# A change to a kernel

A Trainium2 kernel in raw Bass. Each change is traced through the code before it is run; then its result is given, and at the end why.

## The inputs

The reference program's inputs, by name, type and shape:

~~~text
L0_attn_x: float32 [16, 256, 128]
L0_attn_Wk: float32 [128, 128]
L0_attn_Wq: float32 [128, 128]
L0_attn_Wv: float32 [128, 128]
L0_ffn_gate_w: float32 [64, 128]
L0_ffn_gate_bias: float32 [64]
L0_ffn_eg_w: float32 [64, 64, 128]
L0_ffn_eu_w: float32 [64, 64, 128]
L0_ffn_ed_w: float32 [64, 128, 64]
L0_ffn_sg_w: float32 [128, 128]
L0_ffn_su_w: float32 [128, 128]
L0_ffn_sd_w: float32 [128, 128]
L0_c: float32 [16, 128]
L0_wmod: float32 [128, 768]
~~~

## The kernel

This version passes the check below. Parts that the changes do not touch are left out, as marked.

~~~python
from contextlib import ExitStack
# ... lines 2 to 7 stand in the diff
AX_X = mybir.AxisListType.X
P = 128
BATCH, SEQ, D = 16, 256, 128
TOKENS = BATCH * SEQ
CT = 512
NC_ = TOKENS // CT
TPC = CT // P
BPC = CT // SEQ
E, INTER, GROUPS, TOPG, TOPK = 64, 64, 8, 4, 6
# ... lines 17 to 24 stand in the diff
EPS = 1e-5
BIG = 1e30
def build(nc, x, cT, wmod, wqT, wkT, wv, gate_wT, gate_bias, w_gu, w_down, comb_dram, out):
    with ExitStack() as ctx:
        def sb(name, shape, dt=F32):
            return ctx.enter_context(nc.sbuf_tensor(name, shape, dt))
        def sem(name):
            return ctx.enter_context(nc.semaphore(name))
# ... lines 33 to 43 stand in the diff
        cT_sb = sb("cT_sb", [P, BATCH])
        silu_c = sb("silu_c", [P, BATCH])
        mod_tmp = sb("mod_tmp", [P, 2, D])
        wmod_sb = sb("wmod_sb", [P, NMOD * D])
        wqT_sb = sb("wqT_sb", [P, D])
        wkT_sb = sb("wkT_sb", [P, D])
        wv_sb = sb("wv_sb", [P, D])
        wqk = sb("wqk", [P, D])
        gate_sb = sb("gate_sb", [P, E])
        bias_sb = sb("bias_sb", [P, E])
        modT = sb("modT", [P, NMOD, BATCH])
        ga_row = sb("ga_row", [BATCH, D])
        ga_all = sb("ga_all", [P, BATCH, D])
        x_all = sb("x_all", [P, TPC * NC_, D])
# ... lines 58 to 61 left out
        xn = [sb(f"xn{n}", [P, TPC, D]) for n in (1, 2)]
        hT = sb("hT", [P, CT])
        gT = sb("gT", [P, CT])
        v_sb = sb("v_sb", [P, TPC, D])
        neg_max = sb("neg_max", [P, TPC])
        sums = sb("sums", [P, TPC])
# ... lines 68 to 74 stand in the diff
        grp_gt = sb("grp_gt", [P, TPC, GROUPS])
        grp_eq = sb("grp_eq", [P, TPC, GROUPS])
        grp_run = sb("grp_run", [P, TPC, GROUPS])
        masked = sb("masked", [P, TPC, E])
        top = sb("top", [P, TPC, 8])
        top_gt = sb("top_gt", [P, TPC, 8])
        cnt = sb("cnt", [P, TPC])
        e_gt = sb("e_gt", [P, TPC, E])
# ... lines 83 to 109 stand in the diff
        x_in = [sem(f"x_in{c}") for c in range(NC_)]
        consts_done = sem("consts_done")
# ... lines 112 to 137 left out
        h2T_done = sem("h2T_done")
        logit_mm = sem("logit_mm")
# ... lines 140 to 142 left out
        combT_done = sem("combT_done")
        act_max_done = sem("act_max_done")
        act_done = sem("act_done")
# ... lines 146 to 168 stand in the diff
        gate_ps = [bank[0], bank[2]]
# ... lines 170 to 179 stand in the diff
        def _(sp):
            for dst, src in ((cT_sb[:], cT), (wqT_sb[:], wqT), (wkT_sb[:], wkT), (wmod_sb[:], wmod),
                             (wv_sb[:], wv), (gate_sb[:], gate_wT),
                             (bias_sb[:], gate_bias.partition_broadcast(P))):
# ... lines 184 to 230 stand in the diff
            def link(ins):
                n[0] += 1
                ins.then_inc(pool_step, 1)
                pool.wait_ge(pool_step, n[0])
            link(nc.gpsimd.memset(ident[:], 0.0))
            link(nc.gpsimd.memset(causal[:], 0.0))
            link(nc.gpsimd.memset(tri[:], 1.0))
            nc.gpsimd.affine_select(out=ident[:], in_=ident[:], compare_op=ALU.not_equal, fill=1.0,
                                    base=0, pattern=[[-1, P]], channel_multiplier=1).then_inc(consts_done, 1)
# ... lines 240 to 274 stand in the diff
            nc.scalar.activation(silu_c[:], cT_sb[:], ACT.Exp, scale=-1.0).then_inc(expc_done, 1)
            act_e.wait_ge(mod_mm, 1)
            nc.scalar.activation(wqk[:], bank[0][:, 0:D], ACT.Copy, scale=float(D) ** -0.5).then_inc(wqk_ready, 1)
            for n in range(BATCH // 4):
                act_e.wait_ge(gab_mm, n + 1)
                nc.scalar.copy(ga_all[:, 4 * n:4 * n + 4, :].rearrange("p b d -> p (b d)"),
                               bank[3 + n][:]).then_inc(gab_ready, 1)
            def modulate(dst, k, src, shift, scale, c, done):
                for q in range(BPC):
                    b = BPC * c + q
                    w = slice(SEQ * q, SEQ * (q + 1))
                    ins = nc.scalar.activation(dst[:, w], src[:, w], ACT.Identity,
                                               bias=modT[:, shift, b:b + 1], scale=modT[:, scale, b:b + 1])
                ins.then_inc(done, 1)
            def attend_a(c):
                act_e.wait_ge(xnT_done[0], c + 1)
                wait(act_e, s_mm, BPC * c)
                if c == 0:
                    act_e.wait_ge(mod_ready, 1)
                modulate(hT, 0, bank[0], SA, CA, c, hT_done)
                act_e.wait_ge(g_mm, c + 1)
                nc.scalar.copy(gT[:], bank[1][:]).then_inc(gT_done, 1)
            def attend_b(c):
                for q in range(BPC):
                    act_e.wait_ge(max_done, BPC * c + q + 1)
                    wait(act_e, pT_mm, BPC * (c - 1) + q + 1)
                    wait(act_e, x2_done, c)
                    for r, w in enumerate((slice(0, P), slice(P, SW))):
                        ins = nc.scalar.activation(probs[:, q, w], bank[3 + q][:, w], ACT.Exp,
# ... lines 304 to 306 left out
                for q in range(BPC):
                    act_e.wait_ge(pT_mm, BPC * c + q + 1)
                    wait(act_e, o_mm, c)
# ... lines 310 to 316 stand in the diff
                nc.scalar.activation(score[:].rearrange("p t e -> p (t e)"), bank[6][:, 0:TPC * E], ACT.Exp,
# ... lines 318 to 375 stand in the diff
                nc.tensor.matmul(bank[1][:, k * BATCH:(k + 1) * BATCH], wmod_sb[:, k * D:(k + 1) * D],
                                 silu_c[:], start=True, stop=True)
            nc.tensor.matmul(bank[2][0:BATCH, 0:D], silu_c[:], wmod_sb[:, GA * D:(GA + 1) * D],
                             start=True, stop=True).then_inc(mod_mm, 1)
            pe.wait_ge(mod_ready, 1)
            for b in range(BATCH):
                ins = nc.tensor.matmul(bank[3 + b // 4][:, (b % 4) * D:(b % 4 + 1) * D],
                                       ident[0:BATCH, b:b + 1].broadcast_to([BATCH, P]), ga_row[:],
# ... lines 384 to 388 left out
            def transposes(k, dst, c):
                pe.wait_ge(xn_done[k], c + 1)
                for t in range(TPC):
                    ins = nc.tensor.transpose(dst[:, t * P:(t + 1) * P], xn[k][:, t, :], ident[:])
                ins.then_inc(xnT_done[k], 1)
            def attend_a(c):
                wait(pe, pT_done, BPC * c - 1)
                transposes(0, bank[0], c)
            def attend_b(c):
                wait(pe, pT_done, BPC * c)
                pe.wait_ge(hT_done, c + 1)
                nc.tensor.matmul(bank[1][:], wqk[:], hT[:], start=True, stop=True).then_inc(g_mm, 1)
                wait(pe, x2_done, c)
# ... lines 402 to 405 left out
            def attend_c(c):
                pe.wait_ge(gT_done, c + 1)
                for q in range(BPC):
                    wait(pe, probs_done, BPC * (c - 1) + q + 1)
# ... lines 410 to 418 left out
            def attend_d(c):
                for q in range(BPC):
                    pe.wait_ge(probs_done, BPC * c + q + 1)
                    for r in range(3):
                        ins = nc.tensor.transpose(bank[q][:, r * P:(r + 1) * P], probs[:, q, r * P:(r + 1) * P],
                                                  ident[:])
                    ins.then_inc(pT_mm, 1)
                pe.wait_ge(v_done, c + 1)
                for q in range(BPC):
                    pe.wait_ge(pT_done, BPC * c + q + 1)
                    o = bank[2]
                    at = 2 * q * D
                    nc.tensor.matmul(o[:, at:at + D], probsT[:, q, 0:P], v_sb[:, 2 * q, :], start=True, stop=True)
                    nc.tensor.matmul(o[:, at + D:at + 2 * D], probsT[:, q, P:2 * P], v_sb[:, 2 * q, :],
                                     start=True, stop=False)
                    ins = nc.tensor.matmul(o[:, at + D:at + 2 * D], probsT[:, q, 2 * P:SW], v_sb[:, 2 * q + 1, :],
                                           start=False, stop=True)
                ins.then_inc(o_mm, 1)
            def route_a(c):
                wait(pe, h2T_done, c)
                transposes(1, bank[5], c)
            def route_b(c):
# ... lines 441 to 456 stand in the diff
                if c >= 1:
                    route_a(c - 1)
                if c < NC_:
                    attend_b(c)
                if c >= 1:
                    route_b(c - 1)
# ... lines 463 to 542 stand in the diff
            n = [0]
            def link(ins):
                n[0] += 1
                ins.then_inc(dve_step, 1)
# ... lines 547 to 556 stand in the diff
            link(v.tensor_scalar(silu_c[:], silu_c[:], 1.0, None, ALU.add))
            link(v.reciprocal(silu_c[:], silu_c[:]))
            v.tensor_tensor(silu_c[:], silu_c[:], cT_sb[:], ALU.mult).then_inc(siluc_done, 1)
            dve.wait_ge(mod_mm, 2)
            link(v.tensor_copy(modT[:].rearrange("p k b -> p (k b)"), bank[1][:, 0:NMOD * BATCH]))
            for k in (CA, CB):
                v.tensor_scalar(modT[:, k, :], modT[:, k, :], 1.0, None, ALU.add)
            link(v.tensor_copy(ga_row[:], bank[2][0:BATCH, 0:D]))
            for g, w in ((modT[:, GB, :], BATCH), (ga_row[:], D)):
                m = mod_tmp[0:g.shape[0], :, 0:w]
                link(v.tensor_scalar(m[:, 0, :], g, 0.0, None, ALU.is_ge))
                link(v.scalar_tensor_tensor(out=m[:, 0, :], in0=g, scalar=0.25, in1=m[:, 0, :],
                                            op0=ALU.max, op1=ALU.mult))
                link(v.tensor_scalar(m[:, 1, :], g, 0.0, None, ALU.is_lt))
                link(v.scalar_tensor_tensor(out=m[:, 1, :], in0=g, scalar=-0.25, in1=m[:, 1, :],
                                            op0=ALU.min, op1=ALU.mult))
                link(v.tensor_tensor(g, m[:, 0, :], m[:, 1, :], ALU.add))
            dve.sem_inc(mod_ready, 1)
            def moments(k, c):
# ... lines 576 to 583 left out
                v.tensor_scalar(veps[k][:], mv[k][:, :, 1], EPS, None, ALU.add).then_inc(var_done[k], 1)
            def normalise(k, c):
                dve.wait_ge(rstd_done[k], c + 1)
                wait(dve, xnT_done[k], c)
# ... lines 588 to 591 left out
            def gated_values(c):
# ... lines 593 to 595 left out
                wait(dve, o_mm, c)
# ... lines 597 to 602 left out
            def maxima(c):
                wait(dve, probs_done, BPC * c)
                for q in range(BPC):
                    dve.wait_ge(s_mm, BPC * c + q + 1)
# ... lines 607 to 610 left out
            def residual(c):
                dve.wait_ge(probs_done, BPC * (c + 1))
# ... lines 613 to 619 left out
                dve.sem_inc(x2_done, 1)
# ... lines 621 to 631 left out
            def routing(c):
# ... lines 633 to 641 left out
                pick(grp[:], seg_g[:], grp_top[:, :, TOPG - 1:TOPG], grp_top[:], top_gt[:], grp_gt[:], grp_eq[:],
                     grp_run[:], TOPG, GROUPS)
                link(v.tensor_tensor(masked[:].rearrange("p t (g e) -> p (t g) e", g=GROUPS),
                                     score[:].rearrange("p t (g e) -> p (t g) e", g=GROUPS),
                                     grp_gt[:].rearrange("p t g -> p (t g)").unsqueeze(2)
                                     .broadcast_to([P, TPC * GROUPS, GE]), ALU.mult))
                for t in range(TPC):
                    ins = v.max(top[:, t, :], masked[:, t, :])
                link(ins)
                pick(masked[:], seg_e[:], top[:, :, TOPK - 1:TOPK], top[:], top_gt[:], e_gt[:], e_eq[:],
                     e_run[:], TOPK, E)
                v.tensor_tensor(masked[:], masked[:], e_gt[:], ALU.mult)
                link(v.tensor_reduce(wsum[:], top[:, :, 0:TOPK], AX_X, ALU.add))
# ... lines 655 to 665 stand in the diff
                if c >= 1:
# ... lines 667 to 674 left out
                if c >= 1:
# ... lines 676 to 738 stand in the diff
    import concourse.bacc as bacc
# ... lines 740 to 748 stand in the diff
        "wmod": a["wmod"],
# ... lines 750 to 754 left out
        "w_gu": np.concatenate([gates, ups], axis=1).transpose(0, 2, 1),
        "w_down": downs.transpose(0, 2, 1),
    }
    arrays = {k: np.ascontiguousarray(v) for k, v in arrays.items()}
# ... lines 759 to 765 stand in the diff
    return r.results[0][_OUT]
~~~

## The check

Each version is built for the chip and then run in the instruction-level simulator with its race detector on. The run must end, and the outputs must be finite and agree with the reference within bounds. A version can fail by a data race, a semaphore race, a deadlock, NaN or inf, wrong values, a read of memory that it has not written, or a refusal by the build. The simulator fills memory that was never written with NaN and refuses most reads of bytes that still belong to an earlier tile.

## Change 1, to the kernel above

~~~diff
--- before.py
+++ after.py
@@ -2,6 +2,7 @@
 import concourse.bass as bass
 from concourse import mybir
 F32 = mybir.dt.float32
+F32R = mybir.dt.float32r
 I32 = mybir.dt.int32
 ALU = mybir.AluOpType
 ACT = mybir.ActivationFunctionType
@@ -17,8 +18,8 @@
 GE = E // GROUPS
 NSH = 2
 EA = E + NSH
-QUAD = 4
-LIST = -(-EA // QUAD) * QUAD
+LIST = E + 2
+MAX_LOOPS = (LIST - 2) // 4
 NMOD = 6
 SA, CA, GA, SB, CB, GB = range(NMOD)
 SW = P + SEQ
@@ -33,11 +34,12 @@
         bank = [ctx.enter_context(nc.psum_tensor(f"bank{i}", [P, 512], F32)) for i in range(8)]
         ident = sb("ident", [P, P])
         causal = sb("causal", [P, P])
-        tri = sb("tri", [EA, EA])
+        tri = sb("tri", [E, E])
         place_no = sb("place_no", [P, LIST])
         expert_no = sb("expert_no", [P, 1])
         ones = sb("ones", [P, 1])
-        quad_start = sb("quad_start", [1, LIST // QUAD])
+        loop_start = sb("loop_start", [1, MAX_LOOPS])
+        zeros = sb("zeros", [P, TOKENS // P])
         seg_e = sb("seg_e", [P, TPC, E])
         seg_g = sb("seg_g", [P, TPC, GROUPS])
         half_neg = sb("half_neg", [P, TPC])
@@ -68,7 +70,9 @@
         rsum = sb("rsum", [P, TPC])
         probs = sb("probs", [P, BPC, SW])
         probsT = sb("probsT", [P, BPC, SW])
-        h2T = sb("h2T", [P, TOKENS])
+        h2T = sb("h2T", [P, CT])
+        h2_hi = sb("h2_hi", [P, TOKENS], F32R)
+        h2_lo = sb("h2_lo", [P, TOKENS], F32R)
         score = sb("score", [P, TPC, E])
         grp = sb("grp", [P, TPC, GROUPS])
         grp_top = sb("grp_top", [P, TPC, 8])
@@ -83,27 +87,27 @@
         e_eq = sb("e_eq", [P, TPC, E])
         e_run = sb("e_run", [P, TPC, E])
         wsum = sb("wsum", [P, TPC])
-        comb = sb("comb", [P, TPC, EA])
-        combT = sb("combT", [EA, NC_, CT])
-        act_max = sb("act_max", [EA, NC_])
-        act = sb("act", [EA, NC_])
-        pos = sb("pos", [EA, NC_])
-        onehot = sb("onehot", [EA, NC_, LIST])
-        comb_list = sb("comb_list", [LIST, 2, CT])
-        lists = sb("lists", [1, NC_ * LIST], I32)
-        before = sb("before", [1, NC_, LIST // QUAD])
-        n_iter = sb("n_iter", [1, NC_])
-        zero8 = sb("zero8", [1, NC_])
-        iter_f = sb("iter_f", [1, NC_ + 1])
-        iter_at = sb("iter_at", [1, NC_ + 1], I32)
-        iter_last = sb("iter_last", [1, NC_], I32)
-        gu = [sb(f"gu_{u}", [P, 2, 2 * INTER]) for u in "ab"]
-        wd = [sb(f"wd_{u}", [P, D]) for u in "ab"]
-        comb_b = [sb(f"comb_{u}", [P, CT]) for u in "ab"]
-        silu = [sb(f"silu_{u}", [P, CT]) for u in "ab"]
-        act_g = [sb(f"weighted_{u}", [P, CT]) for u in "ab"]
-        act_h = [sb(f"hidden_{u}", [P, CT]) for u in "ab"]
-        zeros = sb("zeros", [P, P])
+        comb = sb("comb", [P, TPC, E])
+        combT = sb("combT", [E, 2, CT])
+        act_max = sb("act_max", [E, NC_])
+        act_any = sb("act_any", [E, 1])
+        act = sb("act", [E, 1])
+        pos = sb("pos", [E, 1])
+        onehot = sb("onehot", [E, LIST])
+        lists = sb("lists", [1, LIST], I32)
+        before = sb("before", [1, MAX_LOOPS])
+        n_act = sb("n_act", [1, 1])
+        n_loops = sb("n_loops", [1, 1])
+        ends = sb("ends", [1, 2], I32)
+        gu_raw = sb("gu_raw", [P, 2, 2 * INTER])
+        gu_hi = [sb(f"gu_hi{u}", [P, 2, 2 * INTER], F32R) for u in range(2)]
+        gu_lo = [sb(f"gu_lo{u}", [P, 2, 2 * INTER], F32R) for u in range(2)]
+        wd = [sb(f"wd{u}", [P, D]) for u in range(2)]
+        comb_b = [sb(f"comb_b{u}", [P, TOKENS]) for u in range(2)]
+        silu = [sb(f"silu{n}", [P, CT]) for n in range(2)]
+        weighted = [sb(f"weighted{n}", [P, CT]) for n in range(2)]
+        hidden = [sb(f"hidden{n}", [P, CT]) for n in range(2)]
+        acc = sb("acc", [P, TOKENS])
         yT = [sb(f"yT{n}", [P, CT]) for n in range(2)]
         y = [sb(f"y{n}", [P, TPC, D]) for n in range(2)]
         weights_in = sem("weights_in")
@@ -146,23 +150,23 @@
         pos_mm = sem("pos_mm")
         onehot_done = sem("onehot_done")
         list_mm = sem("list_mm")
-        comb_list_mm = sem("comb_list_mm")
-        comb_list_done = sem("comb_list_done")
+        h2_split = sem("h2_split")
         comb_out = [sem(f"comb_out{n}") for n in range(2)]
         tables_done = sem("tables_done")
-        gu_in = [sem(f"gu_in_{u}") for u in "ab"]
-        wd_in = [sem(f"wd_in_{u}") for u in "ab"]
-        comb_in = [sem(f"comb_in_{u}") for u in "ab"]
-        gate_mm = [sem(f"gate_mm_{u}") for u in "ab"]
-        up_mm = [sem(f"up_mm_{u}") for u in "ab"]
-        silu_done = [sem(f"silu_done_{u}") for u in "ab"]
-        weighted_done = [sem(f"weighted_done_{u}") for u in "ab"]
-        hidden_done = [sem(f"hidden_done_{u}") for u in "ab"]
-        down_mm = [sem(f"down_mm_{u}") for u in "ab"]
-        y_mm = [sem(f"y_mm{n}") for n in range(2)]
-        yT_done = [sem(f"yT_done{n}") for n in range(2)]
-        yT_mm = [sem(f"yT_mm{n}") for n in range(2)]
-        y_done = [sem(f"y_done{n}") for n in range(2)]
+        gu_in = sem("gu_in")
+        gu_split = sem("gu_split")
+        wd_in = [sem(f"wd_in{u}") for u in range(2)]
+        comb_in = [[sem(f"comb_in{u}_{h}") for h in range(2)] for u in range(2)]
+        gate_mm = sem("gate_mm")
+        up_mm = sem("up_mm")
+        silu_done = sem("silu_done")
+        weighted_done = sem("weighted_done")
+        hidden_done = sem("hidden_done")
+        down_mm = sem("down_mm")
+        acc_done = sem("acc_done")
+        yT_done = sem("yT_done")
+        yT_mm = sem("yT_mm")
+        y_done = sem("y_done")
         y_out = [sem(f"y_out{n}") for n in range(2)]
         x_v = x.rearrange("b (s p) d -> p (b s) d", p=P)
         out_v = out.rearrange("b (s p) d -> p (b s) d", p=P)
@@ -170,10 +174,14 @@
         up_ps = [bank[1], bank[3]]
         out_ps = [bank[4], bank[5]]
         t_ps = [bank[6], bank[7]]
+        def steps(at, c):
+            return at + (NC_ + c + 1)
+        def chunk_cols(c):
+            return slice(CT * c, CT * (c + 1))
         def tiles(c):
             return slice(TPC * c, TPC * (c + 1))
         def wait(eng, s, n):
-            if n > 0:
+            if not isinstance(n, int) or n > 0:
                 eng.wait_ge(s, n)
         block = ctx.enter_context(nc.Block())
         @block.sync
@@ -184,47 +192,48 @@
                 sp.dma_start(dst, src).then_inc(weights_in, 16)
             for c in range(NC_):
                 sp.dma_start(x_all[:, tiles(c), :], x_v[:, tiles(c), :]).then_inc(x_in[c], 16)
+            for k in range(NSH):
+                sp.dma_start(gu_raw[:, :, INTER * k:INTER * (k + 1)],
+                             w_gu[E + k].rearrange("p (h n) -> p h n", h=2)).then_inc(gu_in, 16)
+                sp.dma_start(wd[0][INTER * k:INTER * (k + 1), :], w_down[E + k]).then_inc(wd_in[0], 16)
+            sp.wait_ge(consts_done, 7)
+            sp.dma_start(comb_dram[E:E + 1, :].rearrange("o (p f) -> (o p) f", p=P), zeros[:]).then_inc(comb_out[0], 16)
             for c in range(NC_):
-                sp.wait_ge(comb_list_done, c + 1)
-                sp.dma_start(comb_dram[c * LIST:(c + 1) * LIST, :],
-                             comb_list[:, c % 2, :]).then_inc(comb_out[c % 2], 16)
+                sp.wait_ge(combT_done, c + 1)
+                sp.dma_start(comb_dram[0:E, chunk_cols(c)], combT[:, c % 2, :]).then_inc(comb_out[c % 2], 16)
             sp.wait_ge(tables_done, 1)
-            for half in range(2):
-                sp.wait_ge(comb_out[half], 16 * NC_ // 2)
-            def load_quads(c, lo, hi):
-                with sp.Fori(lo, hi) as i:
-                    at = nc.s_assert_within(sp.snap(c * LIST + (i - lo) * QUAD), 0, NC_ * LIST - QUAD, skip_runtime_bounds_check_because="a chunk has at most LIST places")
-                    for u in range(2):
-                        sp.wait_ge(up_mm[u], i)
-                        who = [sp.value_load(lists[0:1, bass.ds(at + 2 * u + k, 1)], min_val=0, max_val=EA - 1)
-                               for k in range(2)]
-                        for k in range(2):
-                            sp.dma_start(gu[u][:, :, INTER * k:INTER * (k + 1)],
-                                         w_gu[bass.ds(who[k], 1)].rearrange("e p (h n) -> (e p) h n", h=2)
-                                         ).then_inc(gu_in[u], 16)
-                        sp.wait_ge(down_mm[u], i)
+            for n in range(2):
+                sp.wait_ge(comb_out[n], 16 * (NC_ // 2 + 1 - n))
+            def load_pass(q, u):
+                who = [sp.value_load(lists[0:1, bass.ds(2 * q + k, 1)], min_val=0, max_val=E)
+                       for k in range(2)]
+                sp.wait_ge(gu_split, q * NC_ + NC_)
+                for k in range(2):
+                    sp.dma_start(gu_raw[:, :, INTER * k:INTER * (k + 1)],
+                                 w_gu[bass.ds(who[k], 1)].rearrange("e p (h n) -> (e p) h n", h=2)
+                                 ).then_inc(gu_in, 16)
+                sp.wait_ge(down_mm, q * NC_)
+                for h in range(2):
+                    w = slice(TOKENS // 2 * h, TOKENS // 2 * (h + 1))
+                    for k in range(2):
+                        sp.dma_start(comb_b[u][INTER * k:INTER * (k + 1), w],
+                                     comb_dram[bass.ds(who[k], 1), w].broadcast_to([INTER, TOKENS // 2])
+                                     ).then_inc(comb_in[u][h], 16)
+                    if h == 0:
                         for k in range(2):
                             sp.dma_start(wd[u][INTER * k:INTER * (k + 1), :],
                                          w_down[bass.ds(who[k], 1)].rearrange("e p n -> (e p) n")
                                          ).then_inc(wd_in[u], 16)
-            def load_chunk(c):
-                lo = sp.value_load(iter_at[0:1, bass.ds(c, 1)], min_val=1, max_val=NC_ * LIST)
-                hi = sp.value_load(iter_at[0:1, bass.ds(c + 1, 1)], min_val=1, max_val=NC_ * LIST)
-                load_quads(c, lo, hi)
-            def store_chunk(n1, par):
-                sp.wait_ge(y_done[par], n1 + 1)
-                sp.dma_start(out_v[:, bass.ds(2 * TPC * n1 + TPC * (par - 2), TPC), :], y[par][:]
-                             ).then_inc(y_out[par], 16)
-            for par in range(2):
-                load_chunk(par)
-            with sp.Fori(1, NC_ // 2) as n:
-                for par in range(2):
-                    load_chunk(2 * n + par)
-                    store_chunk(n, par)
-            for par in range(2):
-                store_chunk(NC_ // 2, par)
-            for par in range(2):
-                sp.wait_ge(y_out[par], 16 * NC_ // 2)
+            last = sp.value_load(ends[0:1, 0:1], min_val=2, max_val=2 * MAX_LOOPS)
+            with sp.Fori(0, last, 2) as q:
+                load_pass(q, 1)
+                load_pass(q + 1, 0)
+            load_pass(last, 1)
+            for c in range(NC_):
+                sp.wait_ge(y_done, c + 1)
+                sp.dma_start(out_v[:, tiles(c), :], y[c % 2][:]).then_inc(y_out[c % 2], 16)
+            for n in range(2):
+                sp.wait_ge(y_out[n], 16 * NC_ // 2)
         @block.gpsimd
         def _(pool):
             n = [0]
@@ -240,35 +249,42 @@
             nc.gpsimd.affine_select(out=causal[:], in_=causal[:], compare_op=ALU.is_ge, fill=-BIG,
                                     base=0, pattern=[[-1, P]], channel_multiplier=1).then_inc(consts_done, 1)
             nc.gpsimd.affine_select(out=tri[:], in_=tri[:], compare_op=ALU.is_gt, fill=0.0,
-                                    base=0, pattern=[[1, EA]], channel_multiplier=-1).then_inc(consts_done, 1)
+                                    base=0, pattern=[[1, E]], channel_multiplier=-1).then_inc(consts_done, 1)
             nc.gpsimd.iota(place_no[:], pattern=[[1, LIST]], base=0, channel_multiplier=0,
                            allow_small_or_imprecise_dtypes=True).then_inc(consts_done, 1)
-            nc.gpsimd.iota(expert_no[:], pattern=[[0, 1]], base=0, channel_multiplier=1,
+            nc.gpsimd.iota(expert_no[:], pattern=[[0, 1]], base=-E, channel_multiplier=1,
                            allow_small_or_imprecise_dtypes=True).then_inc(consts_done, 1)
-            nc.gpsimd.iota(quad_start[:], pattern=[[QUAD, LIST // QUAD]], base=0, channel_multiplier=0,
+            nc.gpsimd.iota(loop_start[:], pattern=[[4, MAX_LOOPS]], base=2, channel_multiplier=0,
                            allow_small_or_imprecise_dtypes=True).then_inc(consts_done, 1)
+            nc.gpsimd.memset(zeros[:], 0.0).then_inc(consts_done, 1)
             link(nc.gpsimd.memset(half_neg[:], -0.5))
             def deviation(k, c):
                 pool.wait_ge(var_done[k], c + 1)
                 nc.gpsimd.tensor_tensor(rstd[k][:], veps[k][:], half_neg[:], ALU.pow).then_inc(rstd_done[k], 1)
+            def split_rows(c):
+                pool.wait_ge(h2T_done, c + 1)
+                link(nc.gpsimd.tensor_copy(h2_hi[:, chunk_cols(c)], h2T[:]))
+                nc.gpsimd.tensor_tensor(h2_lo[:, chunk_cols(c)], h2T[:], h2_hi[:, chunk_cols(c)],
+                                        ALU.subtract).then_inc(h2_split, 1)
             for c in range(NC_ + 1):
                 if c < NC_:
                     deviation(0, c)
                 if c >= 1:
                     deviation(1, c - 1)
+                    split_rows(c - 1)
+            def weight_pass(at, u):
+                for c in range(NC_):
+                    if c % (NC_ // 2) == 0:
+                        pool.wait_ge(comb_in[u][c // (NC_ // 2)], at * 2 + (16 + 16 * u))
+                    pool.wait_ge(silu_done, steps(at, c))
+                    nc.gpsimd.tensor_tensor(weighted[c % 2][:], silu[c % 2][:], comb_b[u][:, chunk_cols(c)],
+                                            ALU.mult).then_inc(weighted_done, 1)
             pool.wait_ge(tables_done, 1)
-            for u in range(2):
-                nc.gpsimd.memset(act_g[u][:, 0:1], 0.0).then_inc(weighted_done[u], 1)
-            with pool.Fori(0, NC_) as c:
-                lo = pool.value_load(iter_at[0:1, bass.ds(c, 1)], min_val=1, max_val=NC_ * LIST)
-                hi = pool.value_load(iter_at[0:1, bass.ds(c + 1, 1)], min_val=1, max_val=NC_ * LIST)
-                with pool.Fori(lo, hi) as i:
-                    for u in range(2):
-                        pool.wait_ge(silu_done[u], i + 1)
-                        pool.wait_ge(comb_in[u], i * 32)
-                        pool.wait_ge(hidden_done[u], i)
-                        nc.gpsimd.tensor_tensor(act_g[u][:], silu[u][:], comb_b[u][:],
-                                                ALU.mult).then_inc(weighted_done[u], 1)
+            last = pool.value_load(ends[0:1, 1:2], min_val=2 * NC_, max_val=2 * MAX_LOOPS * NC_)
+            with pool.Fori(0, last, 2 * NC_) as at:
+                weight_pass(at, 1)
+                weight_pass(at + NC_, 0)
+            weight_pass(last, 1)
         @block.scalar
         def _(act_e):
             act_e.wait_ge(weights_in, 16 * 7)
@@ -310,7 +326,9 @@
                     nc.scalar.copy(probsT[:, q, :], bank[q][:, 0:SW]).then_inc(pT_done, 1)
             def route_a(c):
                 act_e.wait_ge(xnT_done[1], c + 1)
-                modulate(h2T[:, c * CT:(c + 1) * CT], 1, bank[5], SB, CB, c, h2T_done)
+                wait(act_e, logit_mm, c)
+                wait(act_e, h2_split, c)
+                modulate(h2T, 1, bank[5], SB, CB, c, h2T_done)
             def route_b(c):
                 act_e.wait_ge(logit_mm, c + 1)
                 wait(act_e, comb_done, c)
@@ -318,58 +336,50 @@
                                      scale=-1.0).then_inc(logit_exp, 1)
             def route_c(c):
                 act_e.wait_ge(combT_mm, c + 1)
-                nc.scalar.copy(combT[:, c, :], bank[7][0:EA, :]).then_inc(combT_done, 1)
+                if c >= 2:
+                    act_e.wait_ge(comb_out[c % 2], 16 * (c // 2 + 1 - c % 2))
+                    act_e.wait_ge(act_max_done, c - 1)
+                nc.scalar.copy(combT[:, c % 2, :], bank[7][0:E, :]).then_inc(combT_done, 1)
+            def silu_step(at, c):
+                act_e.wait_ge(gate_mm, steps(at, c))
+                nc.scalar.activation(silu[c % 2][:], gate_ps[c % 2][:], ACT.Silu).then_inc(silu_done, 1)
+            def gated_sums(at, c):
+                act_e.wait_ge(acc_done, steps(at, c))
+                wait(act_e, yT_mm, c - 1)
+                for q in range(BPC):
+                    w = slice(SEQ * q, SEQ * (q + 1))
+                    ins = nc.scalar.activation(yT[c % 2][:, w], acc[:, CT * c + SEQ * q:CT * c + SEQ * (q + 1)],
+                                               ACT.Identity, scale=modT[:, GB, BPC * c + q:BPC * c + q + 1])
+                ins.then_inc(yT_done, 1)
             for c in range(NC_ + 1):
                 if c < NC_:
                     attend_a(c)
                 if c >= 1:
                     route_a(c - 1)
                     route_b(c - 1)
+                if c == NC_:
+                    silu_step(-NC_, 0)
+                    silu_step(-NC_, 1)
                 if c < NC_:
                     attend_b(c)
                 if c >= 1:
                     route_c(c - 1)
-            for c in range(NC_):
-                act_e.wait_ge(comb_list_mm, c + 1)
-                wait(act_e, comb_out[c % 2], 16 * (c // 2))
-                nc.scalar.copy(comb_list[:, c % 2, :], bank[c % 2][0:LIST, :]).then_inc(comb_list_done, 1)
+            for c in range(2, NC_):
+                silu_step(-NC_, c)
             act_e.wait_ge(tables_done, 1)
-            for half in range(2):
-                act_e.wait_ge(comb_out[half], 16 * NC_ // 2)
-            for u in range(2):
-                nc.scalar.activation(silu[u][:, 0:1], ones[:], ACT.Silu).then_inc(silu_done[u], 1)
-            for par in range(2):
-                nc.scalar.copy(yT[par][:, 0:1], ones[:]).then_inc(yT_done[par], 1)
-            def chunk(n, par):
-                c = 2 * n + par
-                lo = act_e.value_load(iter_at[0:1, bass.ds(c, 1)], min_val=1, max_val=NC_ * LIST)
-                hi = act_e.value_load(iter_at[0:1, bass.ds(c + 1, 1)], min_val=1, max_val=NC_ * LIST)
-                with act_e.Fori(lo, hi) as i:
-                    at = nc.s_assert_within(act_e.snap(c * LIST + (i - lo) * QUAD), 0, NC_ * LIST - QUAD, skip_runtime_bounds_check_because="a chunk has at most LIST places")
-                    for u in range(2):
-                        act_e.wait_ge(weighted_done[u], i)
-                        for k in range(2):
-                            act_e.dma_start(comb_b[u][INTER * k:INTER * (k + 1), :],
-                                            comb_dram[bass.ds(at + 2 * u + k, 1), :].broadcast_to([INTER, CT])
-                                            ).then_inc(comb_in[u], 16)
-                    for u in range(2):
-                        act_e.wait_ge(gate_mm[u], i + 1)
-                        act_e.wait_ge(weighted_done[u], i)
-                        nc.scalar.activation(silu[u][:], gate_ps[u][:], ACT.Silu).then_inc(silu_done[u], 1)
-                act_e.wait_ge(y_mm[par], n + 1)
-                act_e.wait_ge(yT_mm[par], n + 1)
-                for q in range(BPC):
-                    w = slice(SEQ * q, SEQ * (q + 1))
-                    ins = nc.scalar.activation(yT[par][:, w], out_ps[par][:, w], ACT.Identity,
-                                               scale=modT[:, GB, bass.ds(c * BPC + q, 1)])
-                ins.then_inc(yT_done[par], 1)
-            with act_e.Fori(0, NC_ // 2) as n:
-                chunk(n, 0)
-                chunk(n, 1)
+            last = act_e.value_load(ends[0:1, 1:2], min_val=2 * NC_, max_val=2 * MAX_LOOPS * NC_)
+            with act_e.Fori(0, last, 2 * NC_) as at:
+                for c in range(2 * NC_):
+                    silu_step(at, c)
+            for c in range(NC_ + 2):
+                if c < NC_:
+                    silu_step(last, c)
+                if c >= 2:
+                    gated_sums(last, c - 2)
         @block.tensor
         def _(pe):
             pe.wait_ge(weights_in, 16 * 7)
-            pe.wait_ge(consts_done, 6)
+            pe.wait_ge(consts_done, 7)
             nc.tensor.matmul(bank[0][:, 0:D], wqT_sb[:], wkT_sb[:], start=True, stop=True).then_inc(mod_mm, 1)
             pe.wait_ge(siluc_done, 1)
             for k in range(NMOD):
@@ -441,16 +451,45 @@
                 pe.wait_ge(h2T_done, c + 1)
                 wait(pe, logit_exp, c)
                 for t in range(TPC):
-                    at = c * CT + t * P
-                    ins = nc.tensor.matmul(bank[6][:, t * E:(t + 1) * E], h2T[:, at:at + P], gate_sb[:],
+                    ins = nc.tensor.matmul(bank[6][:, t * E:(t + 1) * E], h2T[:, t * P:(t + 1) * P], gate_sb[:],
                                            start=True, stop=True)
                 ins.then_inc(logit_mm, 1)
             def route_c(c):
                 pe.wait_ge(comb_done, c + 1)
                 wait(pe, combT_done, c)
                 for t in range(TPC):
-                    ins = nc.tensor.transpose(bank[7][0:EA, t * P:(t + 1) * P], comb[:, t, :], ident[:])
+                    ins = nc.tensor.transpose(bank[7][0:E, t * P:(t + 1) * P], comb[:, t, :], ident[:])
                 ins.then_inc(combT_mm, 1)
+            def gate_up(at, u, c):
+                if c == 0:
+                    pe.wait_ge(gu_split, at + 2 * NC_)
+                if isinstance(at, int):
+                    pe.wait_ge(h2_split, c + 1)
+                hi, lo = h2_hi[:, chunk_cols(c)], h2_lo[:, chunk_cols(c)]
+                for half, dst, done in ((0, gate_ps[c % 2], gate_mm), (1, up_ps[c % 2], up_mm)):
+                    nc.tensor.matmul(dst[:], gu_lo[u][:, half, :], hi, start=True, stop=False)
+                    nc.tensor.matmul(dst[:], gu_hi[u][:, half, :], lo, start=False, stop=False)
+                    nc.tensor.matmul(dst[:], gu_hi[u][:, half, :], hi, start=False, stop=True).then_inc(done, 1)
+            def down(at, u, c):
+                if c == 0:
+                    pe.wait_ge(wd_in[u], at * 2 + (16 + 32 - 16 * u))
+                if c < 0:
+                    u = 1 - u
+                wait(pe, acc_done, steps(at, c - 2))
+                pe.wait_ge(hidden_done, steps(at, c))
+                nc.tensor.matmul(out_ps[c % 2][:], wd[u][:], hidden[c % 2][:], start=True,
+                                 stop=True).then_inc(down_mm, 1)
+            def expert_pass(at, u):
+                for c in range(NC_):
+                    gate_up(at, u, c)
+                    down(at, u, c - 1)
+            def transpose_out(c):
+                pe.wait_ge(yT_done, c + 1)
+                wait(pe, y_done, c - 1)
+                for t in range(TPC):
+                    ins = nc.tensor.transpose(t_ps[c % 2][:, t * P:(t + 1) * P], yT[c % 2][:, t * P:(t + 1) * P],
+                                              ident[:])
+                ins.then_inc(yT_mm, 1)
             for c in range(NC_ + 1):
                 if c < NC_:
                     attend_a(c)
@@ -463,80 +502,36 @@
                 if c < NC_:
                     attend_c(c)
                     attend_d(c)
-                if c >= 1:
+                if c >= 1 and c < NC_:
                     route_c(c - 1)
+            gate_up(-NC_, 0, 0)
+            gate_up(-NC_, 0, 1)
+            route_c(NC_ - 1)
+            down(-NC_, 0, 0)
+            gate_up(-NC_, 0, 2)
             pe.wait_ge(act_done, 1)
-            nc.tensor.matmul(bank[5][0:EA, 0:NC_], tri[:], act[:], start=True, stop=True)
-            nc.tensor.matmul(bank[6][0:1, 0:NC_], ones[0:EA, :], act[:], start=True, stop=True).then_inc(pos_mm, 1)
+            nc.tensor.matmul(bank[6][0:E, 0:1], tri[:], act[:], start=True, stop=True)
+            nc.tensor.matmul(bank[6][0:1, 2:3], ones[0:E, :], act[:], start=True, stop=True).then_inc(pos_mm, 1)
+            down(-NC_, 0, 1)
+            gate_up(-NC_, 0, 3)
             pe.wait_ge(onehot_done, 1)
-            for c in range(NC_):
-                nc.tensor.matmul(bank[3 + c // 4][0:1, (c % 4) * LIST:(c % 4 + 1) * LIST], expert_no[0:EA, :],
-                                 onehot[:, c, :], start=True, stop=True).then_inc(list_mm, 1)
-            for c in range(NC_):
-                wait(pe, comb_list_done, c - 1)
-                nc.tensor.matmul(bank[c % 2][0:LIST, :], onehot[:, c, :], combT[:, c, :],
-                                 start=True, stop=True).then_inc(comb_list_mm, 1)
-            pe.wait_ge(comb_list_done, NC_)
+            nc.tensor.matmul(bank[7][0:1, 0:LIST], expert_no[0:E, :], onehot[:], start=True,
+                             stop=True).then_inc(list_mm, 1)
+            for c in range(4, NC_):
+                down(-NC_, 0, c - 1)
+                gate_up(-NC_, 0, c)
             pe.wait_ge(tables_done, 1)
-            for u in range(2):
-                for s in (gate_mm[u], up_mm[u], down_mm[u]):
-                    pe.sem_inc(s, 1)
-            for par in range(2):
-                pe.sem_inc(yT_mm[par], 1)
-            def gate_up(u, i, c):
-                xs = h2T[:, bass.ds(c * CT, CT)]
-                pe.wait_ge(gu_in[u], i * 32)
-                pe.wait_ge(silu_done[u], i)
-                nc.tensor.matmul(gate_ps[u][:], gu[u][:, 0, :], xs, start=True,
-                                 stop=True).then_inc(gate_mm[u], 1)
-                pe.wait_ge(hidden_done[u], i)
-                nc.tensor.matmul(up_ps[u][:], gu[u][:, 1, :], xs, start=True,
-                                 stop=True).then_inc(up_mm[u], 1)
-            def down(u, i, par, last=False):
-                pe.wait_ge(wd_in[u], i * 32)
-                pe.wait_ge(hidden_done[u], i + 1)
-                nc.tensor.matmul(out_ps[par][:], wd[u][:], act_h[u][:], start=False, stop=last,
-                                 skip_group_check=True).then_inc(down_mm[u], 1)
-            def transpose_out(n1, par):
-                pe.wait_ge(yT_done[par], n1 + 1)
-                pe.wait_ge(y_done[par], n1)
-                for t in range(TPC):
-                    ins = nc.tensor.transpose(t_ps[par][:, t * P:(t + 1) * P], yT[par][:, t * P:(t + 1) * P],
-                                              ident[:])
-                ins.then_inc(yT_mm[par], 1)
-            def chunk(n, par, has_next=True, out_before=True):
-                c = 2 * n + par
-                lo = pe.value_load(iter_at[0:1, bass.ds(c, 1)], min_val=1, max_val=NC_ * LIST)
-                last = pe.value_load(iter_last[0:1, bass.ds(c, 1)], min_val=2, max_val=NC_ * LIST)
-                pe.wait_ge(yT_done[par], n + 1)
-                nc.tensor.matmul(out_ps[par][:], zeros[:], h2T[:, 0:CT], start=True, stop=False,
-                                 skip_group_check=True)
-                with pe.Fori(lo, last) as i:
-                    gate_up(1, i, c)
-                    down(0, i, par)
-                    gate_up(0, i + 1, c)
-                    down(1, i, par)
-                gate_up(1, last, c)
-                down(0, last, par)
-                if has_next:
-                    gate_up(0, last + 1, c + 1)
-                pe.wait_ge(wd_in[1], last * 32)
-                pe.wait_ge(hidden_done[1], last + 1)
-                nc.tensor.matmul(out_ps[par][:], wd[1][:], act_h[1][:], start=False, stop=True,
-                                 skip_group_check=True).then_inc(down_mm[1], 1)
-                pe.wait_ge(down_mm[1], last + 1)
-                pe.sem_inc(y_mm[par], 1)
-                if out_before:
-                    transpose_out(n + par, 1 - par)
-            gate_up(0, 1, 0)
-            chunk(0, 0, out_before=False)
-            chunk(0, 1)
-            with pe.Fori(1, NC_ // 2 - 1) as n:
-                chunk(n, 0)
-                chunk(n, 1)
-            chunk(NC_ // 2 - 1, 0)
-            chunk(NC_ // 2 - 1, 1, has_next=False)
-            transpose_out(NC_ // 2, 1)
+            last = pe.value_load(ends[0:1, 1:2], min_val=2 * NC_, max_val=2 * MAX_LOOPS * NC_)
+            with pe.Fori(0, last, 2 * NC_) as at:
+                expert_pass(at, 1)
+                expert_pass(at + NC_, 0)
+            for c in range(NC_ + 3):
+                if c < NC_:
+                    gate_up(last, 1, c)
+                if c >= 3:
+                    transpose_out(c - 3)
+                if c <= NC_:
+                    down(last, 1, c - 1)
         @block.vector
         def _(dve):
             v = nc.vector
@@ -547,10 +542,7 @@
                 dve.wait_ge(dve_step, n[0])
             link(v.memset(ones[:], 1.0))
             v.memset(seg_e[:], 1.0)
-            v.memset(seg_g[:], 1.0)
-            v.memset(zeros[:], 0.0)
-            v.memset(zero8[:], 0.0)
-            link(v.memset(comb[:], 1.0))
+            link(v.memset(seg_g[:], 1.0))
             v.memset(seg_e[:, :, 0:1], 0.0)
             link(v.memset(seg_g[:, :, 0:1], 0.0))
             dve.wait_ge(expc_done, 1)
@@ -655,11 +647,46 @@
                 link(v.tensor_scalar(wsum[:], wsum[:], 1e-8, None, ALU.add))
                 link(v.reciprocal(wsum[:], wsum[:]))
                 wait(dve, combT_mm, c)
-                v.tensor_tensor(comb[:, :, NSH:EA], masked[:], wsum[:].unsqueeze(2).broadcast_to([P, TPC, E]),
+                v.tensor_tensor(comb[:], masked[:], wsum[:].unsqueeze(2).broadcast_to([P, TPC, E]),
                                 ALU.mult).then_inc(comb_done, 1)
             def activity(c):
                 dve.wait_ge(combT_done, c + 1)
-                v.tensor_reduce(act_max[:, c:c + 1], combT[:, c, :], AX_X, ALU.max).then_inc(act_max_done, 1)
+                v.tensor_reduce(act_max[:, c:c + 1], combT[:, c % 2, :], AX_X, ALU.max).then_inc(act_max_done, 1)
+            def split_weights(at, u):
+                dve.wait_ge(gu_in, at * 4 + 96)
+                link(v.tensor_copy(gu_hi[u][:], gu_raw[:]))
+                v.tensor_tensor(gu_lo[u][:], gu_raw[:], gu_hi[u][:], ALU.subtract).then_inc(gu_split, NC_)
+            def hidden_step(at, c):
+                if isinstance(at, int):
+                    dve.wait_ge(silu_done, steps(at, c))
+                    src = silu
+                else:
+                    dve.wait_ge(weighted_done, at + (c + 1))
+                    src = weighted
+                dve.wait_ge(up_mm, steps(at, c))
+                v.tensor_tensor(hidden[c % 2][:], up_ps[c % 2][:], src[c % 2][:], ALU.mult).then_inc(hidden_done, 1)
+            def sum_step(at, c):
+                dve.wait_ge(down_mm, steps(at, c))
+                a = acc[:, chunk_cols(c % NC_)]
+                if isinstance(at, int):
+                    v.tensor_copy(a, out_ps[c % 2][:]).then_inc(acc_done, 1)
+                else:
+                    v.tensor_tensor(a, out_ps[c % 2][:], a, ALU.add).then_inc(acc_done, 1)
+            def sums_pass(at, u):
+                for c in range(NC_):
+                    hidden_step(at, c)
+                    sum_step(at, c - 1)
+                    if c == NC_ // 2:
+                        split_weights(at, 1 - u)
+            def finish(c):
+                dve.wait_ge(yT_mm, c + 1)
+                wait(dve, y_out[c % 2], 16 * (c // 2))
+                v.tensor_tensor(y[c % 2][:].rearrange("p t d -> p (t d)"), t_ps[c % 2][:],
+                                x_all[:, tiles(c), :].rearrange("p t d -> p (t d)"), ALU.add).then_inc(y_done, 1)
+            v.memset(acc[:, chunk_cols(NC_ - 1)], 0.0)
+            dve.wait_ge(gu_in, 32)
+            link(v.tensor_copy(gu_hi[0][:], gu_raw[:]))
+            v.tensor_tensor(gu_lo[0][:], gu_raw[:], gu_hi[0][:], ALU.subtract).then_inc(gu_split, NC_)
             for c in range(NC_ + 1):
                 if c < NC_:
                     moments(0, c)
@@ -676,63 +703,46 @@
                     routing(c - 1)
                 if c < NC_:
                     residual(c)
-                if c >= 1:
+                if c >= 1 and c < NC_:
                     activity(c - 1)
+            hidden_step(-NC_, 0)
+            hidden_step(-NC_, 1)
+            activity(NC_ - 1)
             dve.wait_ge(act_max_done, NC_)
-            v.tensor_scalar(act[:], act_max[:], 0.0, None, ALU.is_gt).then_inc(act_done, 1)
+            link(v.tensor_reduce(act_any[:], act_max[:], AX_X, ALU.max))
+            v.tensor_scalar(act[:], act_any[:], 0.0, None, ALU.is_gt).then_inc(act_done, 1)
+            sum_step(-NC_, 0)
+            hidden_step(-NC_, 2)
             dve.wait_ge(pos_mm, 1)
-            v.tensor_copy(n_iter[:], bank[6][0:1, 0:NC_])
-            link(v.tensor_copy(pos[:], bank[5][0:EA, 0:NC_]))
-            for c in range(NC_):
-                ins = v.tensor_scalar(onehot[:, c, :], place_no[0:EA, :], pos[:, c:c + 1], act[:, c:c + 1],
-                                      ALU.is_equal, ALU.mult)
-            ins.then_inc(onehot_done, 1)
-            nq = LIST // QUAD
-            link(v.tensor_tensor(before[:], quad_start[:].unsqueeze(1).broadcast_to([1, NC_, nq]),
-                                 n_iter[:].unsqueeze(2).broadcast_to([1, NC_, nq]), ALU.is_lt))
-            link(v.tensor_reduce(n_iter[:], before[:], AX_X, ALU.add))
-            link(v.tensor_scalar(n_iter[:], n_iter[:], 2.0, None, ALU.max))
-            v.memset(iter_f[:, 0:1], 1.0)
-            link(v.tensor_tensor_scan(iter_f[:, 1:NC_ + 1], n_iter[:], zero8[:], 1.0, ALU.add, ALU.add))
-            v.tensor_copy(iter_at[:], iter_f[:])
-            v.tensor_scalar(iter_last[:], iter_f[:, 1:NC_ + 1], -1.0, None, ALU.add)
-            dve.wait_ge(list_mm, NC_)
-            for h in range(2):
-                ins = v.tensor_copy(lists[:, h * 4 * LIST:(h + 1) * 4 * LIST], bank[3 + h][0:1, 0:4 * LIST])
-            link(ins)
-            for u in range(2):
-                dve.sem_inc(hidden_done[u], 1)
-            for par in range(2):
-                dve.sem_inc(y_done[par], 1)
+            v.tensor_copy(n_act[:], bank[6][0:1, 2:3])
+            link(v.tensor_copy(pos[:], bank[6][0:E, 0:1]))
+            v.tensor_scalar(onehot[:], place_no[0:E, :], pos[:], act[:], ALU.is_equal,
+                            ALU.mult).then_inc(onehot_done, 1)
+            link(v.tensor_scalar(before[:], loop_start[:], n_act[:], None, ALU.is_lt))
+            link(v.tensor_reduce(n_loops[:], before[:], AX_X, ALU.add))
+            link(v.tensor_scalar(n_loops[:], n_loops[:], 1.0, None, ALU.max))
+            v.tensor_scalar(ends[:, 0:1], n_loops[:], 2.0, None, ALU.mult)
+            v.tensor_scalar(ends[:, 1:2], n_loops[:], 2.0 * NC_, None, ALU.mult)
+            sum_step(-NC_, 1)
+            hidden_step(-NC_, 3)
+            dve.wait_ge(list_mm, 1)
+            link(v.tensor_scalar(lists[:], bank[7][0:1, 0:LIST], float(E), None, ALU.add))
             dve.sem_inc(tables_done, 1)
-            def finish(n1, par, first=False):
-                c = 2 * n1 + par - 2
-                dve.wait_ge(yT_mm[par], n1 + 1)
-                if not first:
-                    dve.wait_ge(y_out[par], 16 * n1 - 16)
-                v.tensor_tensor(y[par][:].rearrange("p t d -> p (t d)"), t_ps[par][:],
-                                x_all[:, bass.ds(c * TPC, TPC), :].rearrange("p t d -> p (t d)"),
-                                ALU.add).then_inc(y_done[par], 1)
-            def chunk(n, par, before_it=True, first=False):
-                c = 2 * n + par
-                lo = dve.value_load(iter_at[0:1, bass.ds(c, 1)], min_val=1, max_val=NC_ * LIST)
-                hi = dve.value_load(iter_at[0:1, bass.ds(c + 1, 1)], min_val=1, max_val=NC_ * LIST)
-                with dve.Fori(lo, hi) as i:
-                    for u in range(2):
-                        dve.wait_ge(weighted_done[u], i + 1)
-                        dve.wait_ge(up_mm[u], i + 1)
-                        dve.wait_ge(down_mm[u], i)
-                        v.tensor_tensor(act_h[u][:], up_ps[u][:], act_g[u][:], ALU.mult).then_inc(hidden_done[u], 1)
-                if before_it:
-                    finish(n + par, 1 - par, first)
-            chunk(0, 0, before_it=False)
-            chunk(0, 1, first=True)
-            chunk(1, 0, first=True)
-            chunk(1, 1)
-            with dve.Fori(2, NC_ // 2) as m:
-                chunk(m, 0)
-                chunk(m, 1)
-            finish(NC_ // 2, 1)
+            for c in range(4, NC_):
+                sum_step(-NC_, c - 1)
+                hidden_step(-NC_, c)
+            split_weights(-NC_, 1)
+            last = dve.value_load(ends[0:1, 1:2], min_val=2 * NC_, max_val=2 * MAX_LOOPS * NC_)
+            with dve.Fori(0, last, 2 * NC_) as at:
+                sums_pass(at, 1)
+                sums_pass(at + NC_, 0)
+            for c in range(NC_ + 3):
+                if c < NC_:
+                    hidden_step(last, c)
+                if c <= NC_:
+                    sum_step(last, c - 1)
+                if c >= 3:
+                    finish(c - 3)
 _OUT = "out"
 def kernel(**inputs):
     import numpy as np
@@ -740,9 +750,9 @@
     from concourse.bass_utils import run_bass_kernel_spmd as run
     a = {k[3:]: np.asarray(v) for k, v in inputs.items()}
     sh = lambda w: w.reshape(NSH, INTER, D)
-    gates = np.concatenate([sh(a["ffn_sg_w"]), a["ffn_eg_w"]])
-    ups = np.concatenate([sh(a["ffn_su_w"]), a["ffn_eu_w"]])
-    downs = np.concatenate([a["ffn_sd_w"].reshape(D, NSH, INTER).transpose(1, 0, 2), a["ffn_ed_w"]])
+    gates = np.concatenate([a["ffn_eg_w"], sh(a["ffn_sg_w"])])
+    ups = np.concatenate([a["ffn_eu_w"], sh(a["ffn_su_w"])])
+    downs = np.concatenate([a["ffn_ed_w"], a["ffn_sd_w"].reshape(D, NSH, INTER).transpose(1, 0, 2)])
     arrays = {
         "x": a["attn_x"],
         "cT": a["c"].T,
@@ -759,7 +769,7 @@
     nc = bacc.Bacc("TRN2", target_bir_lowering=False, num_devices=1)
     args = [nc.dram_tensor(k, v.shape, mybir.dt.from_np(v.dtype), kind="ExternalInput").ap()
             for k, v in arrays.items()]
-    args.append(nc.dram_tensor("comb_dram", [NC_ * LIST, CT], F32).ap())
+    args.append(nc.dram_tensor("comb_dram", [E + 1, TOKENS], F32).ap())
     args.append(nc.dram_tensor(_OUT, (BATCH, SEQ, D), F32, kind="ExternalOutput").ap())
     build(nc, *args)
     r = run(nc, [arrays], core_ids=[0])
~~~

### Trace

1. Hunks in diff order.
 - Header: `F32R`, `LIST = E + 2` = 66, `MAX_LOOPS` = 16.
 - Buffers: `tri` [64,64], `loop_start`, `zeros` [P,32], `h2T` one chunk, `h2_hi`/`h2_lo` F32R, `comb` [P,4,64], `combT` [64,2,512], one global list, `gu_raw`/`gu_hi`/`gu_lo`, wide `comb_b`, `acc`.
 - Semaphores: single counters `gate_mm`, `up_mm`, `silu_done`, `weighted_done`, `hidden_done`, `down_mm`, `acc_done`; new `gu_split`, `h2_split`.
 - Helpers: `steps(at, c)` = at + 9 + c; `wait` accepts registers.
 - SP: shared weights first, zero row of `comb_dram`, `load_pass` loop, static stores.
 - Pool: `zeros`, `split_rows`, `weight_pass`.
 - ACT: `route_a`, `route_c`, `silu_step`, `gated_sums`.
 - PE: `gate_up`, `down`, a hand-interleaved shared pass, `expert_pass`, tail.
 - DVE: split of weights, `hidden_step`, `sum_step`, a hand-interleaved shared pass, loops, `finish`.
 - Host: experts placed before shared ones; `comb_dram` [65, 4096].

2. Constants. Pool increments `consts_done` for three selects, three iotas and `memset(zeros[:])`: 7. PE and SP wait for 7. The zero-row DMA views 4096 columns as 128 x 32, which matches `zeros`. Closed by `sp.wait_ge(consts_done, 7)`.

3. `comb_out` with two DMAs on one semaphore. The zero row and chunk 0 both raise `comb_out[0]`. ACT at c=2 waits 16*(1+1-0)=32, everything issued by then, because chunk 2's store needs `combT_done` 3. At c=3 the wait is 16 on `comb_out[1]`; at c=7 it is 16*(3+1-1)=48, three stores. SP's final waits are 80 and 64, both full totals. No partial completion can satisfy them.

4. `combT` and `h2T` reuse. `combT[:, 0]` at c=2 is rewritten after `act_max_done` >= 1, i.e. `activity(0)`. `h2T` at chunk c waits `logit_mm` >= c and `h2_split` >= c, so both readers, PE and Pool, have finished chunk c-1. In `split_rows` the `link` orders the copy into `h2_hi` before the subtraction reads it. Sound.

5. List arithmetic. `expert_no` holds e-64; empty places sum to 0 and become 64 after `float(E)` is added. Row 64 of `w_gu` exists, and `comb_dram` row 64 is zero. With 64 active experts `n_loops` is 16, the last pass is q=32, and it reads place 65 of 66. In range.

6. Banks on entry to the shared pass. `gate_up(-8,0,0)` writes banks 0 and 1. Their last readers were the `probsT` copies, and `attend_d(7)` waited `pT_done` 16. Bank 2 was read by `residual(7)`; `route_a(7)` on PE waits `xn_done[1]` >= 8, later in the DVE chain (the body of `residual` is left out). Bank 3 was released by `probs_done` 16. Bank 5 was released by `h2T_done` 8 in `route_b(7)`. Bank 6 is rewritten after `comb_done` 8 and `act_done`, both later than `logit_exp`. No conflict shows here.

7. First weights. DVE waits `gu_in` 32, both shared loads, then raises `gu_split` by 8. `gate_up(-8,0,0)` waits -8+16=8. `down(-8,0,0)` waits `wd_in[0]` >= -16+48=32. Both counts can be met exactly.

8. The shared pass on PE, unrolled from its lines: `gate_up` 0, `gate_up` 1, `route_c(7)`, `down` 0, `gate_up` 2, the position matmuls, `down` 1, `gate_up` 3, the list matmul. Then `for c in range(4, NC_): down(-NC_, 0, c - 1); gate_up(-NC_, 0, c)` gives `down` 3, `gate_up` 4, `down` 4, `gate_up` 5, `down` 5, `gate_up` 6, `down` 6, `gate_up` 7. Is `down` 2 issued anywhere? The straight lines give 0 and 1; the loop begins at 3; the wrap-around `down(at, u, c - 1)` with c=0 supplies only chunk 7. Chunk 2 has no `down`.

9. The DVE side: `hidden_step` 0, 1, `activity(7)`, `sum_step` 0, `hidden_step` 2, `sum_step` 1, `hidden_step` 3, then in the loop `sum_step(-NC_, c - 1)` first: `sum_step` 3, `hidden_step` 4, and so on. `sum_step` 2 is missing likewise. Could the two omissions cancel? The waits use absolute numbers from `steps`, so the counts decide.

10. Counts up to the loop.
 - `down` 0: `wait(acc_done, -1)` is skipped; `hidden_done` >= 1; `down_mm` = 1.
 - `sum_step` 0: `down_mm` >= 1; `acc_done` = 1. `hidden_step` 2: `silu_done` >= 3, `up_mm` >= 3, met after `gate_up` 2.
 - `down` 1: `acc_done` threshold 0, skipped; `hidden_done` >= 2; `down_mm` = 2.
 - `sum_step` 1: `acc_done` = 2. `hidden_step` 3: `hidden_done` = 4.
 - The list matmul needs `onehot_done`, which precedes `sum_step` 1; DVE then waits `list_mm` 1 and raises `tables_done`. This part proceeds.

11. Loop, c=4. PE `down` 3 waits `acc_done` >= steps(-8,1)=2, met, and `hidden_done` >= 4, met; it raises `down_mm` to 3. `gate_up` 4 runs without a blocking wait, raising `gate_mm` and `up_mm` to 5. DVE `sum_step` 3 executes `dve.wait_ge(down_mm, steps(-8, 3))`, which is 4. `down_mm` is 3.

12. Next on PE is `down` 4: `acc_done` >= steps(-8,2)=3, while `acc_done` is 2 and only the stalled `sum_step` 3 can raise it. It also needs `hidden_done` >= 5, from `hidden_step` 4 behind that same wait. PE waits on DVE and DVE waits on PE. `down_mm` is incremented only by `down`, and `acc_done` only by `sum_step`, so no other engine frees them.

13. Other engines. ACT completes `silu_step` 4 and stops at `gate_mm` >= 6. SP has issued nothing that raises the stuck semaphores; it reaches `load_pass(1, 0)` at most and waits for `gu_split` 16, which DVE cannot give. Pool stops at `silu_done` >= 9. All five queues are stuck.

14. Something earlier? Buffer reuse before the stall: `hidden[0]` is rewritten by `hidden_step` 2 after `sum_step` 0 saw `down` 0; `silu[0]` by `silu_step` 2 after `gate_mm` 3, behind `down` 0 and so behind `hidden_step` 0. `gate_up` 4 rewrites banks 0/1 after `hidden_done` >= 4. Space: `x_all`, `acc`, `h2_hi`, `h2_lo` and two `comb_b` take 96 KiB, and the rest is far from the 208 KiB the Trainium skill (SBUF page) gives as usable. The two starts in bank 6 form complete groups, so cleared bits lose nothing (PSUM page).

15. Weighing. Chunk 2 of `acc` would also stay unwritten, but execution never reaches its readers. The circular wait depends on no timing or data and comes first. Forecast: the run hangs in the shared pass, with DVE at `down_mm` >= 4 and PE at `acc_done` >= 3.

Verdict before the run: it deadlocks (chance of passing: 3 in 100).

### Result

The version deadlocked.

~~~text
DeadlockException: Deadlock detected!
simulate(): machine quiescent with 10 timeline(s) still parked — deadlock:
  Core 0: DVE waits for PE, PE waits for DVE.
  The program has branches, so an instruction said to be still to come may never run.
  Core 0: DVE is stuck at I-2960 (TensorCopy, kernel.py:672): down_mm (Sem168) is 3 and must be >= 4. PE I-1577 (Matmult, kernel.py:480) would add 1, but comes 1 instruction after I-1576, where PE is stuck; 27 more instructions would add to it.
  Core 0: PE is stuck at I-1576 (EventSemaphore, just before kernel.py:480): acc_done (Sem169) is 2 and must be >= 3. DVE I-2960 (TensorCopy, kernel.py:672) would add 1, but DVE is stuck at it; 28 more instructions would add to it.
  Core 0: PL is stuck at I-464 (TensorTensor, kernel.py:280): silu_done (Sem165) is 5 and must be >= 9. ACT I-858 (Activation, kernel.py:345) would add 1, but ACT is stuck at it; 26 more instructions would add to it.
  Core 0: SP is stuck at I-3274 (FusedRegOps, just before kernel.py:212): gu_split (Sem156) is 8 and must be >= 16. DVE I-2982 (TensorTensor, kernel.py:658) would add 8, but comes 14 instructions after I-2960, where DVE is stuck; 2 mor
~~~

## Trying a fix

Steps 8, 9, 11 and 12 found this fault: DVE stuck at `down_mm` 3 of 4, PE at `acc_done` 2 of 3, because both hand-written straight parts end without chunk 2. One missing call on each queue must be supplied; later calls keep their order. The printed message is cut.

~~~diff
--- before.py
+++ after.py
@@ -518,4 +518,5 @@
             nc.tensor.matmul(bank[7][0:1, 0:LIST], expert_no[0:E, :], onehot[:], start=True,
                              stop=True).then_inc(list_mm, 1)
+            down(-NC_, 0, 2)
             for c in range(4, NC_):
                 down(-NC_, 0, c - 1)
@@ -729,4 +730,5 @@
             link(v.tensor_scalar(lists[:], bank[7][0:1, 0:LIST], float(E), None, ALU.add))
             dve.sem_inc(tables_done, 1)
+            sum_step(-NC_, 2)
             for c in range(4, NC_):
                 sum_step(-NC_, c - 1)
~~~

`down` 2 needs `acc_done` 1 and `hidden_done` 3, both already raised, and lifts `down_mm` to 3 for `sum_step` 2. Then `down` 3 and `sum_step` 3 meet at 4, and seven downs precede the wrap-around that supplies chunk 7. No buffer is added. The remaining risk is the register loops and the F32R numerics; their printed counts agree, so a pass is likely. Chance of passing: 86 in 100.

The patched version failed with a data race.

~~~text
RaceCondition: Single-core race (core 0)
READ(gu_hi0) without proper synchronization with prior op WRITE(gu_hi0) which is DVE instruction #676, but this READ is only synchronized with DVE instructions through #672.
Prior Instruction I-3054 : DVE TensorCopy wait:S[gu_in]>=R[DVE_tmp_3051] out=[dt.float32r@gu_hi0_set:[[256, 128], [1, 256]]] in=[dt.float32@gu_raw_set:[[256, 128], [1, 256]]]  update:S[dve_step]++1
Current Instruction I-3056 : DVE TensorTensor out=[dt.float32r@gu_lo0_set:[[256, 128], [1, 256]]] in=[dt.float32@gu_raw_set:[[256, 128], [1, 256]], dt.float32r@gu_hi0_set:[[256, 128], [1, 256]]] op=AluOpType.subtract  update:S[gu_split]+=8
~~~

### A second try, on top of the first

The first fault is gone: the shared pass completes and a fault that the hang hid now shows. The race concerns `gu_hi0`, which the DVE copy in `split_weights` writes and the subtraction after it reads. They are ordered only by `link`, whose wait uses `n[0]`, a number fixed when the code is built. Change 1 put this `link` inside `dve.Fori`. In the first iteration the copy raises `dve_step` exactly to that number. In the second iteration `dve_step` has passed it already, so the wait holds before the new copy ends, which matches a read synchronised only through #672 against write #676. This repair uses a threshold that advances with `at`, and a semaphore of its own gives it. `split_weights` also serves `gu_hi1`, so both are mended; the printed Pool and DVE loops hold no other `link`.

~~~diff
--- before.py
+++ after.py
@@ -155,4 +155,5 @@
         tables_done = sem("tables_done")
         gu_in = sem("gu_in")
+        gu_hi_done = sem("gu_hi_done")
         gu_split = sem("gu_split")
         wd_in = [sem(f"wd_in{u}") for u in range(2)]
@@ -656,5 +657,6 @@
             def split_weights(at, u):
                 dve.wait_ge(gu_in, at * 4 + 96)
-                link(v.tensor_copy(gu_hi[u][:], gu_raw[:]))
+                v.tensor_copy(gu_hi[u][:], gu_raw[:]).then_inc(gu_hi_done, NC_)
+                dve.wait_ge(gu_hi_done, at + 2 * NC_)
                 v.tensor_tensor(gu_lo[u][:], gu_raw[:], gu_hi[u][:], ALU.subtract).then_inc(gu_split, NC_)
             def hidden_step(at, c):
~~~

The call with `at` = -8 raises `gu_hi_done` to 8 and waits for 8; `at` = 0 gives 16 and 16, and each later split adds 8 to both. Every wait thus counts its own copy, and the next increment comes after that wait. One semaphore is added and no buffer. The straight-line split before the chunks keeps its `link`, whose number is exact there. The untried parts are later iterations and the tail, whose counts agree. Chance of passing: 85 in 100.

The patched version passed the check.

The run confirms that both faults are gone: the shared pass completes and the split in the loop is ordered. This cures both; it was not run on a chip. The first try's "their printed counts agree" was false: `link` in `dve.Fori` had a fixed threshold. The race message names no iteration; the second follows from the code. The `link` in the split before the chunks runs once, so its number holds.

## Why change 1 failed

A counter waited on by chunk index needs one increment for every chunk up to that index; the absolute numbers from `steps` make this rule. Before the change some chunks were unrolled by hand too, but PE and DVE each called `chunk` for every chunk from 0 to 7.

On a semaphore that only rises, a threshold fixed at build time orders a single execution. Where each trip of a register loop must wait for its own work, it must grow with the trip, as `at` does. Before the change the printed register loops held no `link`.

The first cycle does not depend on timing, so a chip would hang too (not run); the Trainium skill's page on debugging hangs lists unsatisfiable semaphore waits as a cause.

The trace in hindsight. The forecast was right. Step 8 decided it by listing the calls and finding no `down` 2; steps 9 to 12 carried that to the counts which the run reported. The message also bears out step 13 for Pool and SP. Step 6 rests in part on the left-out body of `residual`, and says so. The unwritten chunk 2 of `acc`, named in step 15, is written in the patched version. The trace never examined `link` inside the `Fori` body, the fault that the hang hid and the second run showed.

To carry over. When a pipelined loop is partly unrolled by hand around other work, list the chunk indices each helper is called with and check for a gap, above all where waits use absolute counts by chunk. For a helper moved into a register loop, check that each wait for work done anew in every trip, on a semaphore that only rises, has a threshold that grows with the trip.
